# A change to a kernel

A Trainium2 kernel in raw Bass. Each change is traced through the code before it is run; then its result is given, and at the end why.

## The inputs

The reference program's inputs, by name, type and shape:

~~~text
L0_attn_hidden_states: float32 [8, 256, 128]
L0_attn_Wq: float32 [128, 128]
L0_attn_Wk: float32 [128, 128]
L0_attn_Wv: float32 [128, 128]
L0_attn_Wb: float32 [4, 128]
L0_attn_qconv_w: float32 [128, 4]
L0_attn_kconv_w: float32 [128, 4]
L0_attn_vconv_w: float32 [128, 4]
L0_attn_fir_short_w: float32 [4, 32, 3]
L0_attn_fir_long_w: float32 [4, 32, 63]
L0_attn_gate_w1: float32 [256, 160]
L0_attn_gate_b1: float32 [256]
L0_attn_gate_w2: float32 [16, 256]
L0_attn_log_temp: float32 [4]
L0_attn_base_bias: float32 [4, 4]
L0_attn_floor_raw: float32 [4, 4]
L0_attn_onorm_w: float32 [32]
L0_attn_Wo: float32 [128, 128]
L0_ffn_Wg: float32 [128, 8]
L0_ffn_W11: float32 [8, 128, 256]
L0_ffn_W12: float32 [8, 128, 256]
L0_ffn_W2: float32 [8, 256, 128]
~~~

## The kernel

This version passes the check below. Parts that the changes do not touch are left out, as marked.

~~~python
from contextlib import ExitStack
import concourse.bass as bass
from concourse import mybir
F32 = mybir.dt.float32
F32R = mybir.dt.float32r
ALU = mybir.AluOpType
ACT = mybir.ActivationFunctionType
AX = mybir.AxisListType
P = 128
B, L, D = 8, 256, 128
H, DH = 4, 32
C = 32
NPAIR = B // 2
TOK = 2 * L
NT = TOK // P
M = TOK // C
# ... lines 17 to 20 left out
NP = 4
HID = 256
E, FF = 8, 256
FC = FF // P
A1_VEC, A2_VEC, MIX_VEC, A1_POOL, B_VEC = 6, 22, 5, 28, 16
PADS_READY, ALL_CONSTS = 7, 33
def gv(*halves):
# ... lines 28 to 41 stand in the diff
        [("sig", 3), ("value", 3), ("fuse", 3), ("centre", 0), ("square", 0)],
        [("y", 0), ("add", 0), ("centre", 3), ("spread", 0)], [("gate", 4), ("sig", 4), ("value", 4), ("fuse", 4)],
# ... lines 44 to 56 stand in the diff
    START[at:at] = rest[:count]
    del rest[:count]
for items in SCAN[:-1]:
    if rest and not any(what == "g" for what, _ in items):
        items.append(rest.pop(0))
assert not rest
# ... lines 63 to 73 stand in the diff
def build(nc, x, early, taps_row, late, flr, w11, w12, w2, out):
    ctx = ExitStack()
    with ctx:
        def sb(name, *shape):
            return ctx.enter_context(nc.sbuf_tensor(name, [P, *shape], F32))
# ... lines 79 to 102 left out
        w11_sb, w12_sb = sb("w11_sb", E, FF), sb("w12_sb", E, FF)
        w11_lo, w12_lo = sb("w11_lo", E, FF), sb("w12_lo", E, FF)
# ... lines 105 to 112 left out
        before, after = sb("before", E, E), sb("after", E, E)
# ... lines 114 to 118 left out
        qk_hc, qk_sq = sb("qk_hc", 2, M, DH), sb("qk_sq", 2, M, DH)
        ss, rn = sb("ss", 2, M), sb("rn", 2, M)
        beta = sb("beta", M, C)
# ... lines 122 to 128 left out
        t16 = sb("t16", M, C)
        kn, q_t, attn_t = (taps_room[:, TOK * k:TOK * k + TOK].rearrange("p (m c) -> p m c", c=C) for k in range(3))
        vb = sb("vb", M, DH)
# ... lines 132 to 140 left out
        stats, stats_t = sb("stats", M, C), sb("stats_t", M, C)
        hm = sb("hm", 2, TOK)
        lg = sb("lg", M, C)
        lb = sb("lb", M, NP)
# ... lines 145 to 151 stand in the diff
        x2t, x2_hi, x2_lo = sb("x2t", TOK), sb("x2_hi", TOK), sb("x2_lo", TOK)
        rs, rt, ru = sb("rs", NT, E), sb("rt", NT, E), sb("ru", NT, E)
        cmp, cmq = (lg[:, M // 2 * k:M // 2 * k + M // 2, :].rearrange("p m t -> p (m t)").rearrange(
            "p (j e f) -> p j e f", e=E, f=E) for k in range(2))
        sg = toep_room[:, NP * TOK:(NP + 2) * TOK].rearrange("p (k n) -> p k n", k=2)
        raw = v_room[:, 0:E * FF].rearrange("p (e f) -> p e f", e=E)
        fu = v_room[:, 0:4 * TOK].rearrange("p (k f n) -> p k f n", k=2, f=FC)
        ps = [ctx.enter_context(nc.psum_tensor(f"ps{i}", [P, 512], F32)) for i in range(8)]
        GATE, VALUE, YB = (5, 0), (6, 1), 7
# ... lines 161 to 172 left out
        osq_ready om_ready orn_ready mix_vec ot_ready wo_done x1_ready
        b_cen b_sq b_ms b_rs xn2_ready x2t_done x2t_ready x2_split w_split raw_loaded r_done r_in r_ex gate_done val_done sg_ready fu_ready
        y2_done acc_done out_stored v_vec a1_vec a2_vec b_vec a1_pool""".split()
        s = {n: sem(n) for n in names}
# ... lines 177 to 183 stand in the diff
            def link(ins, n=1):
                count[0] += n
                ins.then_inc(s[name], 1)
                eng.wait_ge(s[name], t * total + count[0])
            def end():
# ... lines 189 to 200 stand in the diff
        def mixed(t, b, last):
            return t if not last else None if t is None else b
        PARTS = (slice(0, NT), slice(NT, 2 * B))
        @block.sync
        def _(sp):
            sp.dma_start(x_sb[:, 0:NT, :], x_d[:, 0:NT, :]).then_inc(s["x_first_loaded"], 16)
            sp.dma_start(early_sb[:, :], early).then_inc(s["early_loaded"], 16)
            sp.dma_start(taps_room[:, :], taps_row.partition_broadcast(P)).then_inc(s["early_loaded"], 16)
            sp.dma_start(late_sb[:, :], late).then_inc(s["late_loaded"], 16)
            sp.dma_start(x_sb[:, NT:2 * B, :], x_d[:, NT:2 * B, :]).then_inc(s["x_rest_loaded"], 16)
            sp.wait_ge(s["zeros_ready"], 1)
            sp.dma_start(shear_d.rearrange("s (g c) k -> (s g) (c k)", g=4), toep_room[:, :]).then_inc(s["shear_stored"], 16)
            sp.wait_ge(s["shear_stored"], 16)
            sheared = bass.AP(shear_d.tensor, 0, [[D * LAGS * C + 1, C], [LAGS * C, D], [1, KL]])
            sp.dma_start(sheared, flr.partition_broadcast(C)).then_inc(s["shear_stored"], 16)
            sp.wait_ge(s["zeros_ready"], 2)
            sp.dma_start(t_d.rearrange("m p j -> p m j"), t16[:, :, :]).then_inc(s["t_zeroed"], 16)
            sp.wait_ge(s["shear_stored"], 32)
            for h in range(H):
                sp.dma_start(toep[C * h:C * h + C, :, :], shear_d[:, C * h:C * h + C, :]).then_inc(s["toep_loaded"], 16)
            sp.wait_ge(s["ln_ms"], 2)
            sp.dma_start(w2_sb[:], w2.rearrange("e (c p) d -> p (e c) d", p=P)).then_inc(s["expert_loaded"], 16)
            sp.wait_ge(s["t_zeroed"], 16)
            def first(u):
                sp.wait_ge(s["a_ready"], u + 1)
                sp.dma_start(a_d.rearrange("m p j -> p m j"), a_hc[:, :, :]).then_inc(s["a_stored"], 16)
                sp.wait_ge(s["a_stored"], u * 16 + 16)
                blocks = a_d.rearrange("m (h k i) j -> k (m h) i j", h=H, k=2)
                for k in range(2):
                    sp.dma_start(a_it[64 * k:64 * k + 64, :, :],
                                 blocks[k, :, :, HB * k:HB * k + HB]).then_inc(s["a_items"], 16)
                sp.wait_ge(s["t_items"], u + 1)
                tblocks = t_d.rearrange("m (h k i) j -> k (m h) i j", h=H, k=2)
                for k in range(2):
                    sp.dma_start(tblocks[k, :, :, HB * k:HB * k + HB],
                                 t_it[64 * k:64 * k + 64, :, :]).then_inc(s["t_stored"], 16)
                freed(sp, "y_done", u)
                freed(sp, "t16t_ready", u)
                sp.wait_ge(s["t_stored"], u * 32 + 32)
                sp.dma_start(t16[:, :, :], t_d.rearrange("m p j -> p m j")).then_inc(s["t16_loaded"], 16)
            first(0)
# ... lines 242 to 250 stand in the diff
            def link(ins):
# ... lines 252 to 261 left out
            pool.memset(t16[:], 0.0).then_inc(s["zeros_ready"], 1)
# ... lines 263 to 286 left out
            def norms(u):
# ... lines 288 to 290 left out
            def first(u):
                chain = chained(pool, "a1_pool", u, A1_POOL)
                pool.wait_ge(s["beta_ready"], u + 1)
                pool.tensor_tensor(nbm[:, :, :], beta[:, :, :], neg_low[:, :].unsqueeze(1).to_broadcast([P, M, C]),
                                   ALU.mult).then_inc(s["nbm_ready"], 1)
                pool.wait_ge(s["at_ready"], u + 1)
                freed(pool, "y_done", u)
                pool.tensor_tensor(a_off_t[:, :, :], a_t[:, :, :], off_up[:, :].unsqueeze(1).to_broadcast([P, M, C]),
                                   ALU.mult).then_inc(s["aoff_ready"], 1)
                pool.wait_ge(s["a_items"], u * 32 + 32)
                freed(pool, "t_stored", u * 32)
                chain(pool.tensor_tensor(t_it[:, :, :], a_it[:, :, :], id16[:, :, :], ALU.add))
                for j in range(1, HB - 1):
                    n = HB - 1 - j
                    pj = prod[:, 0:n * j].rearrange("p (i k) -> p i k", k=j)
                    chain(pool.tensor_tensor(pj, a_it[:, j + 1:HB, j:j + 1].to_broadcast([P, n, j]),
                                             t_it[:, j:j + 1, 0:j].to_broadcast([P, n, j]), ALU.mult))
                    ins = pool.tensor_tensor(t_it[:, j + 1:HB, 0:j], t_it[:, j + 1:HB, 0:j], pj, ALU.add)
                    if j < HB - 2:
                        chain(ins)
                    else:
                        ins.then_inc(s["t_items"], 1)
                chain.end()
# ... lines 314 to 320 stand in the diff
                    pool.wait_ge(s["b_ms"], b + 1)
                    pool.tensor_tensor(st2[:, 2, :], st2[:, 1, :], mh[:, 0:NT], ALU.pow).then_inc(s["b_rs"], 1)
                if u is not None:
                    norms(u)
                    first(u)
                if u is None and t is not None:
# ... lines 327 to 341 stand in the diff
                for h in range(H):
# ... lines 343 to 345 left out
            def chunks(ms, bank, n, lhs, rhs):
                for m in ms:
                    ins = heads(bank(m), n * m % 512, n, lambda q: lhs(q, m), lambda q: rhs(q, m),
                                start=True, stop=True)
# ... lines 350 to 363 stand in the diff
                for j in range(NT):
                    ins = pe.transpose(ps[i][:, P * j:P * j + P], xn[:, NT * i + j, :], ident[:, :])
# ... lines 366 to 373 left out
            def conv(u, part):
# ... lines 375 to 380 stand in the diff
                                    start=(k == 0), stop=(k == 3))
# ... lines 382 to 386 left out
            def project_beta(u):
                pe.wait_ge(s["w_scaled"], 9)
                pe.wait_ge(s["k_silu"], u + 1)
                pe.matmul(ps[1][:, :], wbe[:, :, :], xnp[:, bass.ds(u * 2, 2), KS:KS + L],
                          start=True, stop=True).then_inc(s["beta_done"], 1)
            def scores(u1, half):
                if half == 0:
                    held()
                    pe.wait_ge(s["kq_ready"], u1)
                    pe.wait_ge(s["q_silu"], u1)
                    pe.wait_ge(s["b_tanh"], u1)
# ... lines 398 to 421 left out
            pe.wait_ge(s["v_ready"], NPAIR)
            pe.wait_ge(s["toep_loaded"], 64)
# ... lines 424 to 427 left out
            def expert_product(bank, high, low, i):
                cols = (slice(None), i // FC, slice(P * (i % FC), P * (i % FC) + P))
# ... lines 430 to 471 stand in the diff
                def fir(c):
                    if b is None:
                        long_filter(c)
                def hidden_x(_):
# ... lines 476 to 480 left out
                def hidden_s(_):
# ... lines 482 to 487 left out
                def logits(_):
                    if t is not None:
# ... lines 490 to 492 left out
                                            start=(k == 0), stop=(k == 1))
# ... lines 494 to 499 stand in the diff
                                            start=True, stop=True)
# ... lines 501 to 507 left out
                def t16_off(_):
                    if t is not None:
                        held()
                        freed(pe, "ex_in", t)
                        pe.wait_ge(s["aoff_ready"], t1)
                        pe.wait_ge(s["t16_loaded"], t_16)
                        chunks(range(M), lambda m: ps[4], 32, lambda q, m: a_off_t[q, m, :],
                               lambda q, m: t16[q, m, :]).then_inc(s["y_done"], 1)
                def t32(_):
                    if t is not None:
                        held()
                        pe.wait_ge(s["y_ready"], t1)
                        pe.wait_ge(s["t16t_ready"], t1)
                        chunks(range(M), lambda m: ps[2], 32, lambda q, m: y_sb[q, m, :],
                               lambda q, m: t16_t[q, m, :]).then_inc(s["t32_done"], 1)
                def w(_):
                    if t is not None:
                        held()
                        pe.wait_ge(s["t32_ready"], t1)
                        pe.wait_ge(s["kb_ready"], t1)
                        chunks(range(M), lambda m: ps[3], 32, lambda q, m: kb[q, m, :],
                               lambda q, m: t32_t[q, m, :]).then_inc(s["w_done"], 1)
# ... lines 530 to 535 stand in the diff
                def router(_):
                    if b is not None:
                        pe.wait_ge(s["expert_loaded"], 16)
                        pe.wait_ge(s["x2t_ready"], b + 1)
                        for j in range(NT):
                            ins = pe.matmul(ps[YB][:, E * j:E * j + E], x2t[:, P * j:P * j + P], wg_sb,
                                            start=True, stop=True)
# ... lines 543 to 556 stand in the diff
                        if n == 0:
                            pe.wait_ge(s["w_ready"], t1)
                            pe.wait_ge(s["vb_ready"], t1)
                            pe.wait_ge(s["moved"], t1)
                        else:
                            pe.wait_ge(s_ready[n - 1], t1)
# ... lines 563 to 571 left out
                    if t is not None:
                        held()
                        pe.wait_ge(u_ready[n], t1)
# ... lines 575 to 586 left out
                                        start=(n == 0), stop=True)
# ... lines 588 to 594 stand in the diff
            def turn(i):
# ... lines 596 to 599 left out
            for g in range(2):
                act.wait_ge(s["ln_cen"], g + 1)
                act.activation(xsq[:, PARTS[g], :], xn[:, PARTS[g], :], ACT.Square).then_inc(s["ln_sq"], 1)
                if g == 0:
                    turn(0)
            def project_v(i):
# ... lines 606 to 609 left out
                act.activation(vf[i % 2][:, :, 2:2 + L], ps[4 + i][:, :].rearrange(half, b=2),
                               ACT.Silu).then_inc(s["v_silu"], 1)
# ... lines 612 to 615 left out
            def k_silu(u):
                act.wait_ge(s["k_done"], u + 1)
                act.activation(kf[:, :, :], ps[1][:, :].rearrange(bank, m=M), ACT.Silu).then_inc(s["k_silu"], 1)
            def q_silu(u):
# ... lines 620 to 648 left out
                               ps[FIR[c]][:, :].rearrange("p (c m) -> p c m", c=8), ACT.Copy).then_inc(s["long_ready"], 1)
# ... lines 650 to 663 stand in the diff
                        act.dma_start(raw, w12.rearrange("e d f -> d e f")).then_inc(s["raw_loaded"], 16)
# ... lines 665 to 672 left out
                def square(p):
                    if t is not None:
                        act.wait_ge(s["cen_ready"], t * NP + PATHS.index(p) + 1)
# ... lines 676 to 682 left out
                def exp_in(_):
# ... lines 684 to 686 left out
                def mix_sq(last):
                    pair = mixed(t, b, last)
# ... lines 689 to 691 left out
                def moved(_):
# ... lines 693 to 699 left out
                def tanh(_):
                    if u is not None:
                        project_beta(u)
                def y_out(_):
# ... lines 704 to 706 left out
                def w_out(_):
# ... lines 708 to 711 left out
                def ln_sq(_):
# ... lines 713 to 715 left out
                def x2t_out(_):
                    if b is not None:
                        act.wait_ge(s["x2t_done"], b + 1)
                        act.activation(x2t[:, :], ps[YB][:, :], ACT.Copy).then_inc(s["x2t_ready"], 1)
                def router(_):
                    if b is not None:
                        act.wait_ge(s["r_in"], b + 1)
                        act.activation(rt[:, :, :], rs[:, :, :], ACT.Exp).then_inc(s["r_ex"], 1)
# ... lines 724 to 742 stand in the diff
                        if n:
# ... lines 744 to 747 left out
                    if t is not None and n < NC - 1:
# ... lines 749 to 751 left out
                        act.activation(s_sb[:, :, :], ps[3][:, 0:2 * DH].rearrange("p (b d) -> p b d", b=2),
# ... lines 753 to 760 stand in the diff
            def flat(a):
# ... lines 762 to 766 left out
            def centre(g):
                part = PARTS[g]
                xt = x_sb[:, part, :]
                dve.wait_ge(s[("x_first_loaded", "x_rest_loaded")[g]], 16)
                norm(dve.tensor_reduce(st[:, 0, part], xt, AX.X, ALU.add))
                dve.scalar_tensor_tensor(xn[:, part, :], st[:, 0, part].unsqueeze(2).to_broadcast([P, part.stop - part.start, D]),
                                         -1.0 / D, xt, ALU.mult, ALU.add).then_inc(s["ln_cen"], 1)
            def variance(g):
                v = st[:, 1, PARTS[g]]
                dve.wait_ge(s["ln_sq"], g + 1)
                norm(dve.tensor_reduce(v, xsq[:, PARTS[g], :], AX.X, ALU.add))
                dve.tensor_scalar(v, v, 1.0 / D, 1e-5, ALU.mult, ALU.add).then_inc(s["ln_ms"], 1)
# ... lines 779 to 806 left out
            def k_hc(u):
                dve.wait_ge(s["k_silu"], u + 1)
                dve.transpose(flat(qk_hc[:, 1, :, :]), flat(kf[:, :, :])).then_inc(s["qk_ready"], 1)
            def q_hc(u):
                dve.wait_ge(s["q_silu"], u + 1)
                dve.transpose(flat(qk_hc[:, 0, :, :]), flat(qf[:, :, :])).then_inc(s["qk_ready"], 1)
            def norms(u, chain):
# ... lines 814 to 859 left out
            first = chained(dve, "a1_vec", 0, A1_VEC)
# ... lines 861 to 875 left out
            step = chained(dve, "stats_zero", 0, 7)
# ... lines 877 to 880 left out
            step(dve.tensor_scalar(floor_hc, floor_hc, 0.05, None, ALU.mult))
            step(dve.tensor_copy(w2e[:, :, :, 0:NP], w2r.rearrange("p (k h j) -> p k h j", k=2, h=H)))
            step(dve.tensor_tensor(wo_sb, wo_sb, on_sb.to_broadcast([P, D]), ALU.mult))
            step.end()
# ... lines 885 to 891 stand in the diff
                    chain = chained(dve, "a2_vec", t, A2_VEC)
# ... lines 893 to 896 left out
                def weigh(_):
# ... lines 898 to 904 left out
                    for j in range(NT):
                        of = rt[:, j:j + 1, :].to_broadcast([P, E, E])
# ... lines 907 to 921 left out
                    chain_b(dve.tensor_reduce(st2[:, 3, :], rs[:, :, :], AX.X, ALU.add))
                    chain_b(dve.tensor_scalar(st2[:, 3, :], st2[:, 3, :], 1e-8, None, ALU.add))
                    chain_b(dve.reciprocal(st2[:, 3, :], st2[:, 3, :]))
# ... lines 925 to 948 stand in the diff
                    if u is not None:
                        normalise(u, first)
# ... lines 951 to 961 left out
                def centre(p):
                    if t is None:
                        return
                    if p in (1, 3):
                        dve.wait_ge(s["long_ready"], 4 if p == 1 else 3)
                    if p == 2:
                        dve.wait_ge(s["delta_ready"], t + 1)
                    mean = pmean[:, p, :].rearrange("p (b n) -> p b n", b=2)
                    chain(dve.tensor_reduce(mean, path(p, t), AX.X, ALU.add))
                    dve.scalar_tensor_tensor(by_batch(pcen[:, p, :, :]), mean.unsqueeze(3).to_broadcast([P, 2, NC, DH]),
                                             -1.0 / DH, path(p, t), ALU.mult, ALU.add).then_inc(s["cen_ready"], 1)
                    dve.tensor_scalar(stats[:, :, 2 * p], pmean[:, p, :], 1.0 / DH, None, ALU.mult)
                def spread(p):
# ... lines 975 to 982 left out
                def exp_in(_):
# ... lines 984 to 992 left out
                def softmax(_):
# ... lines 994 to 1005 left out
                def mix(part):
                    def step(last):
                        pair = mixed(t, b, last)
                        if pair is None:
                            return
                        for p in ((0, 1), (2, 3), ())[part]:
                            weight = pr[:, :, p:p + 1].rearrange("p (b n) i -> p b n i", b=2)
                            ins = dve.tensor_tensor(by_batch(pcen[:, p, :, :]), path(p, pair),
                                                    weight.to_broadcast([P, 2, NC, DH]), ALU.mult)
                        if part < 2:
                            chain_m[last](ins)
                        else:
                            chain_m[last](dve.tensor_tensor(pcen[:, 0:2, :, :], pcen[:, 0:2, :, :], pcen[:, 2:4, :, :],
                                                              ALU.add))
                            dve.tensor_tensor(oh[:, :, :], pcen[:, 0, :, :], pcen[:, 1, :, :],
                                              ALU.add).then_inc(s["mix_ready"], 1)
                    return step
                def mean_square(last):
                    pair = mixed(t, b, last)
                    if pair is not None:
                        dve.wait_ge(s["osq_ready"], pair + 1)
                        chain_m[last](dve.tensor_reduce(gm[:, :], psq[:, 0, :, :], AX.X, ALU.add))
                        dve.tensor_scalar(gm[:, :], gm[:, :], 1.0 / DH, 1e-5, ALU.mult, ALU.add).then_inc(s["om_ready"], 1)
                def scale(last):
                    pair = mixed(t, b, last)
                    if pair is not None:
                        dve.wait_ge(s["orn_ready"], pair + 1)
                        chain_m[last](dve.tensor_tensor(oh[:, :, :], oh[:, :, :],
                                                          g1[:, :].unsqueeze(2).to_broadcast([P, M, DH]), ALU.mult))
                        dve.transpose(o_t[:, :], flat(oh[:, :, :])).then_inc(s["ot_ready"], 1)
                        chain_m[last].end()
# ... lines 1037 to 1044 stand in the diff
                        dve.wait_ge(s["t16_loaded"], t * 16 + 16)
                        dve.transpose(flat(t16_t[:, :, :]), flat(t16[:, :, :])).then_inc(s["t16t_ready"], 1)
# ... lines 1047 to 1052 left out
                def t32_add(_):
# ... lines 1054 to 1060 left out
                def beta_hc(_):
                    if u is not None:
                        to_beta(u, first)
# ... lines 1064 to 1069 stand in the diff
                def ln_var(_):
                    if b is not None:
                        dve.wait_ge(s["b_sq"], b + 1)
                        chain_b(dve.tensor_reduce(st2[:, 1, :], sq2[:, :, :], AX.X, ALU.add))
                        dve.tensor_scalar(st2[:, 1, :], st2[:, 1, :], 1.0 / D, 1e-5, ALU.mult, ALU.add).then_inc(s["b_ms"], 1)
                def ln_out(_):
                    if b is not None:
                        dve.wait_ge(s["b_rs"], b + 1)
                        dve.tensor_tensor(cen2[:, :, :], cen2[:, :, :], st2[:, 2, :].unsqueeze(2).to_broadcast([P, NT, D]),
                                          ALU.mult).then_inc(s["xn2_ready"], 1)
# ... lines 1080 to 1085 stand in the diff
                                          ALU.subtract).then_inc(s["x2_split"], 1)
                def router(_):
                    if b is not None:
# ... lines 1089 to 1091 left out
                        dve.tensor_tensor(rs[:, :, :], ps[YB][:, 0:NT * E].rearrange("p (j e) -> p j e", e=E),
                                          st2[:, 3, :].unsqueeze(2).to_broadcast([P, NT, E]),
                                          ALU.subtract).then_inc(s["r_in"], 1)
# ... lines 1095 to 1102 left out
                steps = {"split": parts_of, "fuse": value, "add": down, "norm": norm, "mask": masked, "weigh": weigh, "centre": centre,
                         "spread": spread, "stats": stats_out, "exp_in": exp_in, "softmax": softmax, "mix0": mix(0),
# ... lines 1105 to 1121 stand in the diff
    import concourse.bacc as bacc
# ... lines 1123 to 1133 left out
                           np.tile(a["onorm_w"], H).reshape(P, 1)], axis=1)
# ... lines 1135 to 1141 stand in the diff
        arrays[f"in_{name}"] = v
        args.append(nc.dram_tensor(f"in_{name}", v.shape, mybir.dt.from_np(v.dtype), kind="ExternalInput").ap())
    args.append(nc.dram_tensor("out_y", _OUT, F32, kind="ExternalOutput").ap())
# ... lines 1145 to 1147 left out
~~~

## The check

Each version is built for the chip and then run in the instruction-level simulator with its race detector on. The run must end, and the outputs must be finite and agree with the reference within bounds. A version can fail by a data race, a semaphore race, a deadlock, NaN or inf, wrong values, a read of memory that it has not written, or a refusal by the build. The simulator fills memory that was never written with NaN and refuses most reads of bytes that still belong to an earlier tile.

## Change 1, to the kernel above

~~~diff
--- before.py
+++ after.py
@@ -28,14 +28,15 @@
     return [(what, i) for i in halves for what in ("gate", "sig", "value", "fuse")]
 def y(e):
     return [("y", e), ("add", e)]
-def centre(p):
-    return [("centre", p), ("square", p)]
-START = [("conv", 0), ("t16t", 0), ("mix0", 1), ("mix1", 1), ("mix2", 1), ("t16", 0), ("conv", 1), ("conv", 2),
-         ("vb", 0), ("y_out", 0), ("k_silu", 0), ("k_hc", 0), ("mix_sq", 1), ("t32", 0), ("conv", 3), ("moved", 0),
-         ("scale0", 1), ("t32_add", 0), ("scale1", 1), ("w", 0), ("w_out", 0), ("out", 1), ("ln_cen", 1),
-         ("ln_sq", 1)]
-SCAN = [[("ln_var", 1)], [("ln_out", 1)], [("x2t", 1)], [("q_silu", 0), ("q_hc", 0), ("qk_sq", 0), ("norms", 0)],
-        [("router", 1), ("beta", 0), ("tanh", 0), ("beta_hc", 0)],
+START = [("conv", 0), ("t16t", 0), ("mix0", 1), ("t16", 0), ("y_out", 0), ("dgate", 12), ("dsig", 12),
+         ("dvalue", 12), ("mix1", 1), ("dfuse", 12), ("dy", 5), ("mix2", 1), ("mix_sq", 1), ("dadd", 5), ("conv", 1),
+         ("k_silu", 0), ("t32", 0), ("scale0", 1), ("vb", 0), ("t32_add", 0), ("moved", 0), ("dgate", 13),
+         ("dsig", 13), ("dvalue", 13), ("dfuse", 13), ("w", 0), ("w_out", 0), ("k_hc", 0), ("dy", 6), ("scale1", 1),
+         ("out", 1), ("dadd", 6), ("conv", 2), ("dgate", 14), ("dsig", 14), ("dvalue", 14)]
+SCAN = [[("ln_cen", 1), ("ln_sq", 1), ("dfuse", 14), ("dgate", 15), ("dsig", 15), ("ln_var", 1), ("conv", 3)],
+        [("dvalue", 15), ("ln_out", 1), ("dfuse", 15)], [("dy", 7), ("x2t", 1), ("dadd", 7)],
+        [("q_silu", 0), ("q_hc", 0), ("qk_sq", 0), ("norms", 0)],
+        [("router", 1), ("beta", 0), ("tanh", 0), ("beta_hc", 0), ("dstore", 0)],
         [("gate", 0), ("sig", 0), ("value", 0), ("fuse", 0)],
         [("gate", 1), ("sig", 1), ("value", 1), ("fuse", 1), ("norm", 0), ("gate", 2)],
         [("sig", 2), ("value", 2), ("gate", 3), ("fuse", 2)], [("g", 0), ("weigh", 0)], [("g", 1), ("mask", 0)],
@@ -44,13 +45,10 @@
         [("gate", 5), ("square", 3), ("sig", 5), ("value", 5), ("spread", 3)], [("fuse", 5)],
         [("gate", 6), ("y", 1), ("add", 1), ("sig", 6), ("value", 6), ("centre", 1), ("square", 1)]]
 TAIL = [("fuse", 6), ("delta", 0), ("gate", 7), ("sig", 7), ("value", 7), ("centre", 2), ("spread", 1), ("fuse", 7),
-        ("y", 2), ("add", 2), ("gate", 8), ("sig", 8), ("value", 8), ("fuse", 8), ("square", 2), ("spread", 2),
-        ("gate", 9), ("sig", 9), ("value", 9), ("fuse", 9), ("stats", 0), ("hidden_x", 0), ("y", 3), ("gate", 10),
-        ("sig", 10), ("add", 3), ("value", 10), ("fuse", 10), ("hidden_s", 0), ("y", 4), ("add", 4), ("gelu", 0),
-        ("gate", 11), ("sig", 11), ("value", 11), ("fuse", 11), ("gate", 12), ("sig", 12), ("value", 12),
-        ("fuse", 12), ("y", 5), ("add", 5), ("logits", 0), ("gate", 13), ("sig", 13), ("value", 13), ("fuse", 13),
-        ("exp_in", 0), ("gate", 14), ("sig", 14), ("value", 14), ("fuse", 14), ("y", 6), ("add", 6), ("exp", 0),
-        ("gate", 15), ("sig", 15), ("value", 15), ("fuse", 15), ("softmax", 0), ("y", 7), ("add", 7)]
+        ("square", 2), ("y", 2), ("add", 2), ("hidden_x", 0), ("spread", 2), ("stats", 0), ("gate", 8), ("sig", 8),
+        ("value", 8), ("fuse", 8), ("hidden_s", 0), ("gate", 9), ("sig", 9), ("value", 9), ("fuse", 9), ("gelu", 0),
+        ("y", 3), ("add", 3), ("logits", 0), ("gate", 10), ("sig", 10), ("value", 10), ("exp_in", 0), ("fuse", 10),
+        ("y", 4), ("exp", 0), ("add", 4), ("gate", 11), ("sig", 11), ("value", 11), ("softmax", 0), ("fuse", 11)]
 rest = [("fir", channel) for channel in range(DH // 2, DH)]
 for what, count in (("t16", 2), ("t32", 2), ("w", 2)):
     at = START.index((what, 0)) + 1
@@ -63,11 +61,12 @@
 SCAN[6].append(("split", 0))
 SCAN[9].append(("reload", 0))
 SCAN[12].append(("split", 1))
-after = TAIL.index(("softmax", 0)) + 1
-LAST_TAIL = TAIL[:after] + [("mix0", 0), ("mix1", 0), ("mix2", 0), ("mix_sq", 0), ("scale0", 0)]
-LAST_TAIL += TAIL[after:] + [("scale1", 0)]
-ALONE = [item for item in [("out", 1), ("ln_cen", 1), ("ln_sq", 1), ("ln_var", 1), ("ln_out", 1), ("x2t", 1),
-                           ("router", 1)] if item not in START] + [("weigh", 0), *gv(0, 1, 2, 3)]
+LAST_TAIL = TAIL + [("mix0", 0), ("gate", 12), ("sig", 12), ("value", 12), ("mix1", 0), ("fuse", 12), ("y", 5),
+                    ("mix2", 0), ("mix_sq", 0), ("add", 5), ("gate", 13), ("sig", 13), ("value", 13), ("scale0", 0),
+                    ("fuse", 13), ("y", 6), ("scale1", 0)]
+ALONE = [("out", 1), ("dadd", 6), ("dgate", 14), ("dsig", 14), ("dvalue", 14), ("ln_cen", 1), ("ln_sq", 1),
+         ("dfuse", 14), ("dgate", 15), ("dsig", 15), ("dvalue", 15), ("ln_var", 1), ("dfuse", 15), ("dy", 7),
+         ("ln_out", 1), ("dadd", 7), ("x2t", 1), ("dstore", 0), ("router", 1), ("weigh", 0), *gv(0, 1, 2, 3)]
 for expert in range(E):
     ALONE += [*y(expert), *gv(*(i for i in (2 * expert + 4, 2 * expert + 5) if i < E * FC))]
 PATHS = (0, 3, 1, 2)
@@ -145,7 +144,7 @@
         g0, gm, g1, pr = sb("g0", M), sb("gm", M), sb("g1", M), sb("pr", M, NP)
         oh = sb("oh", M, DH)
         o_t = sb("o_t", TOK)
-        x1 = sb("x1", NT, D)
+        x1_two = [sb(f"x1_{k}", NT, D) for k in range(2)]
         cen2 = sb("cen2", NT, D)
         sq2 = psq[:, NP - 1, :, :].rearrange("p m d -> p (m d)").rearrange("p (j d) -> p j d", d=D)
         st2 = sb("st2", 4, NT)
@@ -177,7 +176,7 @@
         u_ready = [sem(f"u_ready{n}") for n in range(NC)]
         s_ready = [sem(f"s_ready{n}") for n in range(NC - 1)]
         def freed(eng, name, value):
-            if not (isinstance(value, int) and value <= 0):
+            if value > 0:
                 eng.wait_ge(s[name], value)
         def chained(eng, name, t, total):
             count = [0]
@@ -189,12 +188,10 @@
                 assert count[0] == total, (name, count[0])
             link.end = end
             return link
-        def pipeline(eng, body):
-            body(1, 0, None)
-            with eng.Fori(1, NPAIR - 1) as t:
-                body(t + 1, t, t - 1)
-            body(None, NPAIR - 1, NPAIR - 2)
-            body(None, None, NPAIR - 1)
+        def pipeline(body):
+            for b in range(-1, NPAIR):
+                of = [pair if 0 <= pair < NPAIR else None for pair in (b + 2, b + 1, b, b - 1)]
+                body(*of)
         block = ctx.enter_context(nc.Block())
         x_d = x.rearrange("b (u p) d -> p (b u) d", p=P)
         out_d = out.rearrange("b (u p) d -> p (b u) d", p=P)
@@ -242,9 +239,8 @@
             sp.wait_ge(s["v_ready"], NPAIR)
             sp.wait_ge(s["short_ready"], NPAIR)
             sp.dma_start(raw, w11.rearrange("e d f -> d e f")).then_inc(s["raw_loaded"], 16)
-            first(1)
-            with sp.Fori(1, NPAIR - 1) as t:
-                first(t + 1)
+            for u in range(1, NPAIR):
+                first(u)
         @block.gpsimd
         def _(pool):
             count = [0]
@@ -314,7 +310,7 @@
             def mix_norm(t):
                 pool.wait_ge(s["om_ready"], t + 1)
                 pool.tensor_tensor(g1[:, :], gm[:, :], mh[:, 0:M], ALU.pow).then_inc(s["orn_ready"], 1)
-            def body(u, t, b):
+            def body(u, t, b, c):
                 if b is not None and t is not None:
                     mix_norm(b)
                 if b is not None:
@@ -327,15 +323,18 @@
                     mix_norm(t)
             norms(0)
             first(0)
-            pipeline(pool, body)
-        def two_banks(u, i):
-            return u is None or i >= 4
-        def bank_of(u, i):
-            return i % 2 if two_banks(u, i) else 0
-        def banks_before(u, i):
-            return max((j for j in range(i) if bank_of(u, j) == bank_of(u, i)), default=None)
-        def out_bank(t, e):
-            return (YB, 2)[e % 2] if t is None else YB
+            pipeline(body)
+        def two_banks(p, i):
+            return p >= 2 or 4 <= i < (12, E * FC)[p]
+        def bank_of(p, i):
+            return i % 2 if two_banks(p, i) else 0
+        def units_before(p, i):
+            same = [p * E * FC + i - j for j in range(1, p * E * FC + i + 1)]
+            same = [g for g in same if bank_of(*divmod(g, E * FC)) == bank_of(p, i)]
+            return same[0] + 1 if same else 0
+        def out_bank(p, e):
+            return (YB, 2)[e % 2] if p == NPAIR - 1 else YB
+        OUT_AFTER = 7
         @block.tensor
         def _(pe):
             def heads(bank, col, n, lhs, rhs, **kw):
@@ -350,14 +349,6 @@
                 return ins
             def held():
                 pe.wait_ge(s["pool_consts"], PADS_READY)
-            def counts(*values):
-                out = []
-                for v in values:
-                    if not isinstance(v, int):
-                        v = pe.snap(v)
-                        pe.wait_ge(s["toep_loaded"], v)
-                    out.append(v)
-                return out
             pe.wait_ge(s["pool_consts"], PADS_READY)
             def turn(i):
                 pe.wait_ge(s["xn_ready"], min(i, 1) + 1)
@@ -375,6 +366,8 @@
                 if part == 0:
                     pe.wait_ge(s["w_scaled"], 8)
                     freed(pe, "attn_ready", u)
+                    if u == NPAIR - 1:
+                        pe.wait_ge(s["fu_ready"], 12)
                 bank, w, done = ((1, wkc, "k_done"), (0, wqc, "q_done"))[part // 2]
                 for k in (part % 2 * 2, part % 2 * 2 + 1):
                     ins = pe.matmul(ps[bank][:, :], w[:, k, :], xnp[:, bass.ds(u * 2, 2), k:k + L],
@@ -430,42 +423,41 @@
                 for k, (a, c) in enumerate(((high, x2_hi), (low, x2_hi), (high, x2_lo))):
                     ins = pe.matmul(bank[:, :], a[cols].bitcast(F32R), c[:, :].bitcast(F32R), start=(k == 0), stop=(k == 2))
                 return ins
-            def body(u, t, b):
-                (u1,) = counts(u + 1) if u is not None else (None,)
-                (t1, t_16) = counts(t + 1, t * 16 + 16) if t is not None else (None, None)
-                def gate(i):
-                    if b is None:
+            def body(u, t, b, c):
+                u1 = None if u is None else u + 1
+                (t1, t_16) = (None, None) if t is None else (t + 1, t * 16 + 16)
+                def gate(i, p=b):
+                    if p is None:
                         return
-                    last = banks_before(u, i)
                     if i == 0:
                         pe.wait_ge(s["w_split"], 4)
-                        pe.wait_ge(s["x2_split"], b * 2 + 2)
-                    elif two_banks(u, i) and not two_banks(u, i - 1):
+                        pe.wait_ge(s["x2_split"], p * 2 + 2)
+                    elif u is not None and two_banks(p, i) and not two_banks(p, i - 1):
                         pe.wait_ge(s["attn_ready"], u + 1)
-                    if last is not None:
-                        pe.wait_ge(s["sg_ready"], b * E * FC + last + 1)
-                    expert_product(ps[GATE[bank_of(u, i)]], w11_sb, w11_lo, i).then_inc(s["gate_done"], 1)
-                def value(i):
-                    if b is None:
+                    freed(pe, "sg_ready", units_before(p, i))
+                    expert_product(ps[GATE[bank_of(p, i)]], w11_sb, w11_lo, i).then_inc(s["gate_done"], 1)
+                def value(i, p=b):
+                    if p is None:
                         return
-                    last = banks_before(u, i)
-                    if last is not None:
-                        pe.wait_ge(s["fu_ready"], b * E * FC + last + 1)
-                    expert_product(ps[VALUE[bank_of(u, i)]], w12_sb, w12_lo, i).then_inc(s["val_done"], 1)
-                def down(e):
-                    if b is None:
+                    freed(pe, "fu_ready", units_before(p, i))
+                    expert_product(ps[VALUE[bank_of(p, i)]], w12_sb, w12_lo, i).then_inc(s["val_done"], 1)
+                def down(e, p=b):
+                    if p is None:
                         return
-                    pe.wait_ge(s["fu_ready"], b * E * FC + FC * e + FC)
-                    yb = ps[out_bank(t, e)]
+                    pe.wait_ge(s["fu_ready"], p * E * FC + FC * e + FC)
+                    yb = ps[out_bank(p, e)]
                     if e == 0:
-                        pe.wait_ge(s["r_in"], b + 1)
-                    elif t is not None or e >= 2:
-                        pe.wait_ge(s["acc_done"], b * E + e - (t is None))
+                        pe.wait_ge(s["r_in"], p + 1)
+                    if e >= OUT_AFTER and p < NPAIR - 1:
+                        pe.wait_ge(s["x1_ready"], p + 2)
+                    freed(pe, "acc_done", p * E + e - (p == NPAIR - 1 and e > 0))
                     for j in range(NT):
                         for f in range(FC):
                             ins = pe.matmul(yb[:, P * j:P * j + P], fu[:, e % 2, f, P * j:P * j + P],
                                             w2_sb[:, FC * e + f, :], start=(f == 0), stop=(f == FC - 1))
                     ins.then_inc(s["y2_done"], 1)
+                def later(step):
+                    return lambda i: step(i, c)
                 def g_half(half):
                     if u is not None:
                         scores(u1, half)
@@ -494,6 +486,8 @@
                         ins.then_inc(s["lg_done"], 1)
                 def output(_):
                     if b is not None:
+                        if c is not None:
+                            pe.wait_ge(s["acc_done"], c * E + OUT_AFTER)
                         pe.wait_ge(s["ot_ready"], b + 1)
                         for j in range(NT):
                             ins = pe.matmul(ps[YB][:, P * j:P * j + P], o_t[:, P * j:P * j + P], wo_sb,
@@ -530,6 +524,7 @@
                 def x2t_turn(_):
                     if b is not None:
                         pe.wait_ge(s["xn2_ready"], b + 1)
+                        freed(pe, "acc_done", b * E)
                         for j in range(NT):
                             ins = pe.transpose(ps[YB][:, P * j:P * j + P], cen2[:, j, :], ident[:, :])
                         ins.then_inc(s["x2t_done"], 1)
@@ -543,14 +538,15 @@
                         ins.then_inc(s["r_done"], 1)
                 steps = {"gate": gate, "value": value, "y": down, "g": g_half, "fir": fir, "hidden_x": hidden_x,
                          "hidden_s": hidden_s, "logits": logits, "out": output, "conv": project_qk, "beta": beta_out,
-                         "t16": t16_off, "t32": t32, "w": w, "x2t": x2t_turn, "router": router}
+                         "t16": t16_off, "t32": t32, "w": w, "x2t": x2t_turn, "router": router,
+                         "dgate": later(gate), "dvalue": later(value), "dy": later(down)}
                 def run(items):
                     for what, i in items:
                         if what in steps:
                             steps[what](i)
-                run(START)
                 if t is None:
                     return run(ALONE)
+                run(START)
                 for n in range(NC):
                     if t is not None:
                         held()
@@ -588,7 +584,7 @@
                         ins.then_inc(s["o_done"], 1)
                     run(SCAN[2 * n + 1])
                 run(TAIL if u is not None else LAST_TAIL)
-            pipeline(pe, body)
+            pipeline(body)
         @block.scalar
         def _(act):
             half = "p (b l) -> p b l"
@@ -650,14 +646,13 @@
             for c in range(2):
                 long_out(c)
             project(1)
-            def body(u, t, b):
-                def gate(i):
-                    if b is None:
+            def body(u, t, b, c):
+                def gate(i, p=b):
+                    if p is None:
                         return
-                    act.wait_ge(s["gate_done"], b * E * FC + i + 1)
-                    if i >= 2:
-                        act.wait_ge(s["fu_ready"], b * E * FC + i - 1)
-                    act.activation(sg[:, i % 2, :], ps[GATE[bank_of(u, i)]][:, :], ACT.Silu).then_inc(s["sg_ready"], 1)
+                    act.wait_ge(s["gate_done"], p * E * FC + i + 1)
+                    freed(act, "fu_ready", p * E * FC + i - 1)
+                    act.activation(sg[:, i % 2, :], ps[GATE[bank_of(p, i)]][:, :], ACT.Silu).then_inc(s["sg_ready"], 1)
                 def reload(_):
                     if b is None:
                         act.wait_ge(s["w_split"], 2)
@@ -724,19 +719,20 @@
                 steps = {"reload": reload, "sig": gate, "fir": fir, "delta": delta, "square": square, "gelu": hidden, "exp": exp_in,
                          "mix_sq": mix_sq, "moved": moved, "k_silu": beside(k_silu), "q_silu": beside(q_silu),
                          "qk_sq": beside(qk_squares), "tanh": tanh, "y_out": y_out, "w_out": w_out, "ln_sq": ln_sq,
-                         "x2t": x2t_out, "router": router}
+                         "x2t": x2t_out, "router": router, "dsig": lambda i: gate(i, c),
+                         "dstore": lambda _: store(c)}
                 def run(items):
                     for what, i in items:
                         if what in steps:
                             steps[what](i)
-                def store():
-                    if b is not None:
-                        act.wait_ge(s["acc_done"], b * E + E)
-                        act.dma_start(out_d[:, bass.ds(b * NT, NT), :], x1[:, :, :]).then_inc(s["out_stored"], 16)
-                run(START)
+                def store(p):
+                    if p is not None:
+                        act.wait_ge(s["acc_done"], p * E + E)
+                        act.dma_start(out_d[:, bass.ds(p * NT, NT), :], x1_two[p % 2][:, :, :]).then_inc(s["out_stored"], 16)
                 if t is None:
                     run(ALONE)
-                    return store()
+                    return store(b)
+                run(START)
                 for n in range(NC):
                     if t is not None:
                         act.wait_ge(s["u_done"], t * NC + n + 1)
@@ -753,8 +749,7 @@
                                        ACT.Copy).then_inc(s_ready[n], 1)
                     run(SCAN[2 * n + 1])
                 run(TAIL if u is not None else LAST_TAIL)
-                store()
-            pipeline(act, body)
+            pipeline(body)
             act.wait_ge(s["out_stored"], 16 * NPAIR)
         @block.vector
         def _(dve):
@@ -885,7 +880,7 @@
             dve.wait_ge(s["long_ready"], 2)
             ahead = chained(dve, "a1_vec", 1, A1_VEC)
             to_hc(1, ahead)
-            def body(u, t, b):
+            def body(u, t, b, c):
                 if u is not None:
                     first = ahead if b is None else chained(dve, "a1_vec", u, A1_VEC)
                 if t is not None:
@@ -925,24 +920,23 @@
                     chain_b(dve.tensor_tensor(rs[:, :, :], rs[:, :, :], st2[:, 3, :].unsqueeze(2).to_broadcast([P, NT, E]),
                                               ALU.mult))
                     chain_b.end()
-                def value(i):
-                    if b is None:
+                def value(i, p=b):
+                    if p is None:
                         return
                     e, f = i // FC, i % FC
-                    dve.wait_ge(s["sg_ready"], b * E * FC + i + 1)
-                    dve.wait_ge(s["val_done"], b * E * FC + i + 1)
-                    if e >= 2:
-                        dve.wait_ge(s["y2_done"], b * E + e - 1)
-                    dve.tensor_tensor(fu[:, e % 2, f, :], sg[:, i % 2, :], ps[VALUE[bank_of(u, i)]][:, :],
+                    dve.wait_ge(s["sg_ready"], p * E * FC + i + 1)
+                    dve.wait_ge(s["val_done"], p * E * FC + i + 1)
+                    freed(dve, "y2_done", p * E + e - 1)
+                    dve.tensor_tensor(fu[:, e % 2, f, :], sg[:, i % 2, :], ps[VALUE[bank_of(p, i)]][:, :],
                                       ALU.mult).then_inc(s["fu_ready"], 1)
-                def down(e):
-                    if b is None:
+                def down(e, p=b):
+                    if p is None:
                         return
-                    dve.wait_ge(s["y2_done"], b * E + e + 1)
-                    if e >= 1:
-                        dve.wait_ge(s["acc_done"], b * E + e)
+                    x1 = x1_two[p % 2]
+                    dve.wait_ge(s["y2_done"], p * E + e + 1)
+                    freed(dve, "acc_done", p * E + e)
                     for j in range(NT):
-                        ins = dve.scalar_tensor_tensor(x1[:, j, :], ps[out_bank(t, e)][:, P * j:P * j + P], rs[:, j, e:e + 1],
+                        ins = dve.scalar_tensor_tensor(x1[:, j, :], ps[out_bank(p, e)][:, P * j:P * j + P], rs[:, j, e:e + 1],
                                                        x1[:, j, :], ALU.mult, ALU.add)
                     ins.then_inc(s["acc_done"], 1)
                 def norm(_):
@@ -1037,8 +1031,8 @@
                 def output(_):
                     if b is not None:
                         dve.wait_ge(s["wo_done"], b + 1)
-                        freed(dve, "out_stored", b * 16)
-                        dve.tensor_tensor(x1[:, :, :], ps[YB][:, :].rearrange("p (j d) -> p j d", j=NT),
+                        freed(dve, "out_stored", b * 16 - 16)
+                        dve.tensor_tensor(x1_two[b % 2][:, :, :], ps[YB][:, :].rearrange("p (j d) -> p j d", j=NT),
                                           x_sb[:, bass.ds(b * NT, NT), :], ALU.add).then_inc(s["x1_ready"], 1)
                 def t16t(_):
                     if t is not None:
@@ -1064,6 +1058,7 @@
                 def ln_cen(_):
                     if b is not None:
                         dve.wait_ge(s["x1_ready"], b + 1)
+                        x1 = x1_two[b % 2]
                         chain_b(dve.tensor_reduce(st2[:, 0, :], x1[:, :, :], AX.X, ALU.add))
                         dve.scalar_tensor_tensor(cen2[:, :, :], st2[:, 0, :].unsqueeze(2).to_broadcast([P, NT, D]), -1.0 / D,
                                                  x1[:, :, :], ALU.mult, ALU.add).then_inc(s["b_cen"], 1)
@@ -1080,6 +1075,7 @@
                 def x2_parts(_):
                     if b is not None:
                         dve.wait_ge(s["x2t_ready"], b + 1)
+                        freed(dve, "val_done", b * E * FC)
                         dve.tensor_copy(x2_hi[:, :].bitcast(F32R), x2t[:, :]).then_inc(s["x2_split"], 1)
                         dve.wait_ge(s["x2_split"], b * 2 + 1)
                         dve.tensor_tensor(x2_lo[:, :].bitcast(F32R), x2t[:, :], x2_hi[:, :],
@@ -1105,17 +1101,18 @@
                          "mix1": mix(1), "mix2": mix(2), "scale0": mean_square, "scale1": scale, "out": output,
                          "t16t": t16t, "vb": v_beta, "t32_add": t32_add, "k_hc": beside(k_hc), "q_hc": beside(q_hc),
                          "norms": beside(norms, first if u is not None else None), "beta_hc": beta_hc, "ln_cen": ln_cen,
-                         "ln_var": ln_var, "ln_out": ln_out, "x2t": x2_parts, "router": router}
+                         "ln_var": ln_var, "ln_out": ln_out, "x2t": x2_parts, "router": router,
+                         "dfuse": lambda i: value(i, c), "dadd": lambda e: down(e, c)}
                 def run(items):
                     for what, i in items:
                         steps.get(what, lambda _: None)(i)
-                run(START)
                 if t is None:
                     return run(ALONE)
+                run(START)
                 for items in SCAN:
                     run(items)
                 run(TAIL if u is not None else LAST_TAIL)
-            pipeline(dve, body)
+            pipeline(body)
 _OUT = (B, L, D)
 def kernel(**inputs):
     import numpy as np
@@ -1135,7 +1132,7 @@
     taps = np.concatenate([a[n].T.reshape(-1) for n in ("qconv_w", "kconv_w", "vconv_w")])
     laid = [("x", a["hidden_states"]), ("early", early), ("taps", taps), ("late", late),
             ("flr", a["fir_long_w"].reshape(D, KL)[:, ::-1]), ("w11", a["W11"]), ("w12", a["W12"]), ("w2", a["W2"])]
-    nc = bacc.Bacc("TRN2", target_bir_lowering=False, num_devices=1)
+    nc = bacc.Bacc("TRN2", target_bir_lowering=False, num_devices=1, dynamic_dma_scratch_size=2048)
     arrays, args = {}, []
     for name, v in laid:
         v = np.ascontiguousarray(v)
~~~

### Trace

1. The diff, in order.
   - `START`, `SCAN`: reordered, with deferred items `dgate/dsig/dvalue/dfuse/dy/dadd/dstore`.
   - `TAIL`, `LAST_TAIL`, `ALONE`: units 12 to 15 and experts 5 to 7 leave the common tail. `LAST_TAIL` and `ALONE` are rewritten.
   - `x1` becomes `x1_two`, two SBUF tensors.
   - `freed` waits for plain positive integers. `pipeline` is fully unrolled with a fourth argument `c`. The `first` loop on the sync queue is unrolled.
   - Bank helpers: `two_banks`, `bank_of`, `units_before`, `out_bank`, `OUT_AFTER = 7` (PSUM banks 5, 0, 6, 1, 7, 2).
   - PE: `counts` removed; `conv` waits `fu_ready` 12; `gate`, `value`, `down` take `p`; `output` and `x2t_turn` wait on `acc_done`. `run(START)` moves below the `t is None` return.
   - ACT: `gate` takes `p`; `store` takes `p`.
   - DVE: `value`, `down` take `p`; `output` and `ln_cen` use `x1_two`; `x2_parts` waits `val_done`.
   - `dynamic_dma_scratch_size=2048` at the builder.

2. Trips of `pipeline`, NPAIR = 4. `range(-1, 4)` gives (u,t,b,c) = (1,0,None,None), (2,1,0,None), (3,2,1,0), (None,3,2,1), (None,None,3,2). The old bodies had the same (u,t,b) sequence. The first body with a non-None `c` is the third, with b = 1 and c = 0.

3. Coverage of units. The body with b = 0 runs gates 0 to 11 and experts 0 to 4. The body with c = 0 runs 12 to 15 and 5 to 7. For b = 2 `LAST_TAIL` runs 12, 13, `y` 5, `add` 5 and `y` 6. `ALONE` then runs `dadd` 6, units 14 and 15, `dy` 7 and `dadd` 7. For b = 3 `ALONE` runs everything. Each unit occurs once per pair, so the counts on `sg_ready`, `fu_ready` and `acc_done` add up.

4. Do gate banks collide with the convolution in banks 0 and 1? For u = 3, part 0 waits `fu_ready` 12, so pair 0's units 0 to 11 have been read out. Units 12 to 15 of pair 0 have `two_banks(0, 12)` false and stay in banks 5 and 6. For p = 1, i = 4 the gate waits `attn_ready` 4. Unit g = 12 has predecessor 11 in bank 5, hence `units_before` = 12 once bank parity is counted: units 10 (bank 5) and 11 (bank 0) differ, so the value is 11, which correctly names unit 10. This closes.

5. `sg` and `fu` reuse. `freed(act, "fu_ready", p * 16 + i - 1)` at p = 1, i = 0 gives 15, meaning unit 14 is fused, the previous holder of `sg[:, 0]`. `freed(dve, "y2_done", p * 8 + e - 1)` at p = 1, e = 0 gives 7, meaning expert 6, the previous holder of `fu[:, 0]`. Closed by these two lines.

6. `x1_two`. Output b = 2 writes buffer 0 after `freed(dve, "out_stored", 16)`, the full count of the first store. The tensor adds 4·128·4 = 2048 bytes per partition, while the smaller scratch setting goes the other way, so no space sum is called for.

7. Bank 7 (YB) is now shared by pair c's down products and pair b's output projection. In `START` the order is `("dy", 6), ("scale1", 1), ("out", 1), ("dadd", 6)`. On PE, `dy` 6 writes YB, then `output` does `pe.wait_ge(s["acc_done"], c * E + OUT_AFTER)`. With c = 0 that is `acc_done` ≥ 7. The increments come from DVE `down`: each `add` e raises the count to e + 1, so 7 is reached only by `dadd` 6.

8. Does DVE reach `dadd` 6 without the PE output? DVE runs the same list in order: `for what, i in items: steps.get(what, ...)(i)`. Its `"out": output` step comes before `"dadd"` 6. That step begins with `dve.wait_ge(s["wo_done"], b + 1)`, at b = 1 a wait for 2. The increment of `wo_done` is in the left-out lines just after the output matmuls; by the name, it can reach 2 only when PE has passed its b = 1 output. PE cannot pass it before `acc_done` 7. So PE waits on DVE's `dadd` 6 while DVE waits on PE's `out`. The queue is in order: the Trainium skill says each engine has its own instruction stream and VectorE's queue is strict FIFO, so `dadd` 6 cannot overtake the waiting step.

9. Could another item lift `acc_done` to 7 earlier? In the body with c = 0 the count stands at 5 from `add` 0 to 4 in pair 0's tail. `dadd` 5 makes 6, before `scale1`. No `add` of pair 1 runs until later in the body. Do the module lines reorder `START`? The printed loops only insert `fir` items after `t16`, `t32` and `w`, which are not YB items. Nothing moves `dadd` 6 ahead of `out`.

10. Is the cycle avoided in the earlier bodies? With c = None, `output` skips its wait and `later(step)` returns at once, so the body with b = 0 passes. The first trip with c = 0 is where both waits are live.

11. The next place has the same shape. `SCAN[2]` is `[("dy", 7), ("x2t", 1), ("dadd", 7)]`. PE `x2t_turn` has `freed(pe, "acc_done", b * E)`, 8 at b = 1, reached only by `dadd` 7. DVE `x2_parts` comes first and waits `x2t_ready` 2, from ACT, which waits `x2t_done` 2 from that PE step. It is a second cycle. In `ALONE`, `dadd` 7 precedes `x2t`, so that one does not recur there, but `("out", 1), ("dadd", 6)` does, with c = 2 and `acc_done` ≥ 23.

12. Other new waits. `dy` 7 waits `x1_ready` p + 2, which `out` of the next pair supplies earlier in the lists. `router` rewrites `rs` in `SCAN[4]`, after `dadd` 7 and behind DVE's wait on `r_done`, which PE raises only after its `x2t_turn` has waited for `acc_done` 8. `x2_parts` waits `val_done` 16, met since `dvalue` 15 precedes in `SCAN[1]`. None of these fails before the cycle.

13. Weighing. The wait cycle in step 8 depends on no timing: in the body with b = 1, PE stops at `acc_done` ≥ 7 and DVE at `wo_done` ≥ 2, each holding the other's increment behind its own wait. No race, NaN or build refusal was found ahead of it. The forecast is that the run stops there with the engines waiting for ever.

Verdict before the run: it deadlocks (chance of passing: 4 in 100).

### Result

The version deadlocked.

~~~text
DeadlockException: Deadlock detected!
simulate(): machine quiescent with 9 timeline(s) still parked — deadlock:
  Core 0: DVE waits for PE, PE waits for DVE.
  Core 0: DVE is stuck at I-5416 (TensorTensor, kernel.py:1035): wo_done (Sem182) is 1 and must be >= 2. PE I-2643 (Matmult, kernel.py:493) would add 1, but comes 4 instructions after I-2639, where PE is stuck; 2 more instructions would add to it.
  Core 0: PE is stuck at I-2639 (EventSemaphore, just before kernel.py:493): acc_done (Sem202) is 6 and must be >= 7. DVE I-5422 (TensorScalarPtr, kernel.py:939) would add 1, but comes 5 instructions after I-5416, where DVE is stuck; 25 more instructions would add to it.
  Core 0: PL is stuck at I-398 (TensorTensor, kernel.py:318): b_ms (Sem186) is 1 and must be >= 2. DVE I-5434 (TensorScalarPtr, kernel.py:1069) would add 1, but comes 11 instructions after I-5416, where DVE is stuck; 2 more instructions would add to it.
  Core 0: SP is stuck at I-109 (DMACopy, kernel.py:223): a_ready (Sem145) is 3 and must be >= 4. DVE I-5529 (TensorTensor, kernel.py:838) would add 1, but comes 67 instructions after I-5416, where DVE is stuck.
  Core 0: ACT is stuck at I-4581 (EventSemaphore, just before kernel.py:655): gate_done (Sem197) is 14 and must be >= 15. PE I-2649 (Matmult, kernel.py:424) would add 1, but comes 9 instructions after I-2639, where PE is stuck; 49 mo
~~~

## Trying a fix

Steps 8 and 11 found it: DVE is stuck at `wo_done` 1 of 2, PE at `acc_done` 6 of 7. Each `dadd` must precede the step that reuses YB, in `START`, `SCAN[2]` and `ALONE`; dropping PE's waits would expose unread sums.

~~~diff
--- before.py
+++ after.py
@@ -33,7 +33,7 @@
          ("k_silu", 0), ("t32", 0), ("scale0", 1), ("vb", 0), ("t32_add", 0), ("moved", 0), ("dgate", 13),
          ("dsig", 13), ("dvalue", 13), ("dfuse", 13), ("w", 0), ("w_out", 0), ("k_hc", 0), ("dy", 6), ("scale1", 1),
-         ("out", 1), ("dadd", 6), ("conv", 2), ("dgate", 14), ("dsig", 14), ("dvalue", 14)]
+         ("dadd", 6), ("out", 1), ("conv", 2), ("dgate", 14), ("dsig", 14), ("dvalue", 14)]
 SCAN = [[("ln_cen", 1), ("ln_sq", 1), ("dfuse", 14), ("dgate", 15), ("dsig", 15), ("ln_var", 1), ("conv", 3)],
-        [("dvalue", 15), ("ln_out", 1), ("dfuse", 15)], [("dy", 7), ("x2t", 1), ("dadd", 7)],
+        [("dvalue", 15), ("ln_out", 1), ("dfuse", 15)], [("dy", 7), ("dadd", 7), ("x2t", 1)],
         [("q_silu", 0), ("q_hc", 0), ("qk_sq", 0), ("norms", 0)],
         [("router", 1), ("beta", 0), ("tanh", 0), ("beta_hc", 0), ("dstore", 0)],
@@ -65,5 +65,5 @@
                     ("mix2", 0), ("mix_sq", 0), ("add", 5), ("gate", 13), ("sig", 13), ("value", 13), ("scale0", 0),
                     ("fuse", 13), ("y", 6), ("scale1", 0)]
-ALONE = [("out", 1), ("dadd", 6), ("dgate", 14), ("dsig", 14), ("dvalue", 14), ("ln_cen", 1), ("ln_sq", 1),
+ALONE = [("dadd", 6), ("out", 1), ("dgate", 14), ("dsig", 14), ("dvalue", 14), ("ln_cen", 1), ("ln_sq", 1),
          ("dfuse", 14), ("dgate", 15), ("dsig", 15), ("dvalue", 15), ("ln_var", 1), ("dfuse", 15), ("dy", 7),
          ("ln_out", 1), ("dadd", 7), ("x2t", 1), ("dstore", 0), ("router", 1), ("weigh", 0), *gv(0, 1, 2, 3)]
~~~

DVE now raises `acc_done` to 7 before it waits for `wo_done`, and to 8 before `x2_parts`; `ALONE` reaches 23 likewise. `dy` 6 and `dy` 7 already precede their adds, so no reverse cycle appears, and no count, item total or space changes. The remaining risk is a race or another cycle in the deferred units or left-out lines, which the stop at b = 1 kept from running. The printed waits speak for a pass. Chance of passing: 85 in 100.

The patched version passed the check.

The run confirms the patched lists pass; no chip ran them. The patch cures the fault: the bank hand-over waits stay, and DVE can now meet them. It gives up no overlap that the waits allowed, since `out` and `x2t` already had to wait for those adds. The `SCAN[2]` and `ALONE` hunks rest on the code, as no run tested either alone. No other printed place needs the swap. The stop had not kept all the deferred work from running: with `gate_done` at 14 and `acc_done` at 6, units 12 and 13 and `dadd` 5 of pair 0 had already run.

## Why change 1 failed

The rule comes from the code: PE and DVE walk one item list in order, so a wait can never be met when the increment it needs stands, on its own engine, behind a wait that needs work the waiting engine does later. Placing each item after the items whose work it waits for rules out such a cycle between items, though not every other order hangs. Before the change, a pair's adds all ended in its own body, ahead of the next pair's `out`, so no add could stand behind it.

A chip would be expected to hang too (not run): the Trainium skill's page Debugging Trainium Hangs lists unsatisfiable semaphore waits as a hang cause.

The trace in hindsight. The forecast was right. Steps 7 to 9 decided it. Step 8 rested on left-out lines for where `wo_done` rises; the message bears it out.

Step 4 has false words: "predecessor 11 in bank 5, hence `units_before` = 12". Unit 11 has `bank_of` 1, so gate bank 0; unit 10 is the last in bank 5, and `units_before` is 11, as the same step's end says. Step 9 places `add` 0 to 4 "in pair 0's tail"; `add` 0 and 1 stand in `SCAN` and only 2 to 4 in `TAIL`, though the count of 5 holds.

Step 11's second cycle (`x2t` against `dadd` 7) is real by the code, but the failing run stopped before it. The patched version lacks it, since `dadd` 7 now stands before `x2t`.

To carry over. When engines walk one ordered item list and wait for each other's work, check for each wait that the increment it needs does not stand, on the engine that makes it, behind a wait that needs later work of the stopped engine, directly or through other engines. An order that puts each item after the items it waits for is enough to avoid this between items.
